# A change to a kernel

A Trainium2 kernel in raw Bass. Each change is traced through the code before it is run; then its result is given, and at the end why.

## The kernel

This version passes the check below. Parts that the changes do not touch are left out, as marked.

~~~python
from contextlib import ExitStack
import concourse.bass as bass
from concourse import mybir
F32 = mybir.dt.float32
I32 = mybir.dt.int32
BF16 = mybir.dt.bfloat16
ALU = mybir.AluOpType
ACT = mybir.ActivationFunctionType
AX_X = mybir.AxisListType.X
DVE = mybir.EngineType.DVE
PE = mybir.EngineType.PE
P = 128
N = 6250
E = 106250
D = 128
NB = -(-N // P)
NR = NB * P
NW = NR + P
G = 8
GE = G * P
T = -(-E // (2 * GE)) * 2 * G
NG = T // G
EP = T * P
R = 7
NI = NB // R
assert NI * R == NB and N < NR
F0 = 64
XC = F0 + 1
H = 8
# ... lines 30 to 35 left out
def load_values(nc, engine, ap, top):
    return nc.values_load_multi_w_load_instructions(
        ap, engines=(engine,), min_val=0, max_val=top, skip_runtime_bounds_check_because=IN_RANGE)[1]
class Space:
# ... lines 40 to 43 left out
    def __exit__(self, *a):
        for sem in self.sems:
            self.nc.sync.sem_clear(sem)
        return self.ctx.__exit__(*a)
    def sb(self, name, shape, dt=F32):
        return self.ctx.enter_context(self.nc.sbuf_tensor(f"{self.tag}_{name}", shape, dt))
    def ps(self, name, shape, dt=F32):
        return self.ctx.enter_context(self.nc.psum_tensor(f"{self.tag}_{name}", shape, dt))
    def sem(self, name):
# ... lines 53 to 64 stand in the diff
        (K.w_o1[:], A["L0_gnn_w_o1"]), (K.b_o1[:], A["L0_gnn_b_o1"].unsqueeze(1)),
        (K.w_o2[:], A["L0_gnn_w_o2"]), (K.b_o2[:], A["L0_gnn_b_o2"].unsqueeze(0)),
        (K.w1[:], A["L1_gnn_W"]), (K.b1[:], A["L1_gnn_b"].unsqueeze(0).broadcast_to([P, D])),
        (K.wqkv[:, 0:D], A["L2_gnn_Wq"]), (K.wqkv[:, D:2 * D], A["L2_gnn_Wk"]), (K.wqkv[:, 2 * D:], A["L2_gnn_Wv"]),
# ... lines 69 to 74 left out
        (K.wm1[:], A["L3_gnn_Wm1"]), (K.wm2[:], A["L3_gnn_Wm2"].rearrange("(m p) d -> p m d", p=P)),
    ]
    pairs += [(K.bn1[:, :, k], A[f"L3_gnn_{n}"].rearrange("(m p) -> p m", p=P)) for k, n in enumerate(("bm1", "g1", "b1", "m1", "v1"))]
    pairs += [(K.bn2[:, k, :], A[f"L3_gnn_{n}"].unsqueeze(0).broadcast_to([P, D])) for k, n in enumerate(("bm2", "g2", "b2", "m2", "v2"))]
# ... lines 79 to 84 stand in the diff
        @block.gpsimd
        def _(pool):
            nc.gpsimd.iota(K.lane[:], [[1, P]], base=0, channel_multiplier=0, allow_small_or_imprecise_dtypes=True)
            nc.gpsimd.iota(K.node_col[:], [[P, NB + 1]], base=0, channel_multiplier=1, allow_small_or_imprecise_dtypes=True)
            nc.gpsimd.memset(K.ident[:], 0.0).then_inc(made, 1)
            nc.gpsimd.memset(K.below[:], 1.0).then_inc(made, 1)
            nc.gpsimd.memset(K.above[:], 1.0).then_inc(made, 1)
            nc.gpsimd.memset(K.rep[:], 0.0).then_inc(made, 1)
            nc.gpsimd.memset(K.ones[:], 1.0)
            pool.wait_ge(made, 4)
            nc.gpsimd.affine_select(out=K.ident[:], in_=K.ident[:], compare_op=ALU.not_equal, fill=1.0, base=0,
                                    pattern=[[-1, P]], channel_multiplier=1).then_inc(made, 1)
            nc.gpsimd.affine_select(out=K.below[:], in_=K.below[:], compare_op=ALU.is_gt, fill=0.0, base=0,
                                    pattern=[[-1, P]], channel_multiplier=1).then_inc(made, 1)
            nc.gpsimd.affine_select(out=K.above[:], in_=K.above[:], compare_op=ALU.is_gt, fill=0.0, base=0,
                                    pattern=[[1, P]], channel_multiplier=-1).then_inc(made, 1)
            nc.gpsimd.affine_select(out=K.rep[:].rearrange("h (g d) -> h g d", g=H), in_=K.rep[:].rearrange("h (g d) -> h g d", g=H),
                                    compare_op=ALU.not_equal, fill=1.0, base=0,
                                    pattern=[[-1, H], [0, HD]], channel_multiplier=1).then_inc(made, 1)
# ... lines 104 to 109 stand in the diff
            nc.vector.tensor_single_scalar(K.key_i[:], K.src_i[:], 7, ALU.logical_shift_right).then_inc(tidy, 1)
            nc.vector.tensor_single_scalar(K.low_i[:], K.src_i[:], P - 1, ALU.bitwise_and).then_inc(tidy, 1)
            dve.wait_ge(tidy, 2)
            nc.vector.tensor_copy(K.src_hi[:], K.key_i[:]).then_inc(tidy, 1)
            nc.vector.tensor_copy(K.src_lo[:], K.low_i[:]).then_inc(tidy, 1)
            dve.wait_ge(tidy, 4)
            nc.vector.tensor_single_scalar(K.key_i[:], K.dst_i[:], 7, ALU.logical_shift_right).then_inc(tidy, 1)
            nc.vector.tensor_single_scalar(K.low_i[:], K.dst_i[:], P - 1, ALU.bitwise_and).then_inc(tidy, 1)
            dve.wait_ge(tidy, 6)
# ... lines 119 to 121 left out
def histograms(nc, K, s):
# ... lines 123 to 133 left out
    src_hot, dst_hot, part, free = s.sem("src_hot"), s.sem("dst_hot"), s.sem("part"), s.sem("free")
    summed, chain, off_done, root, zeroed = (s.sem(n) for n in ("summed", "chain", "off", "root", "zeroed"))
    def step(dve, ins, n):
        ins.then_inc(chain, 1)
        dve.wait_ge(chain, n)
    with nc.Block() as block:
        @block.vector
        def _(dve):
            nc.vector.memset(zero[:], 0.0).then_inc(zeroed, 1)
            with nc.vector.Fori(0, NG // 2) as i:
                for h in range(2):
                    cols = bass.ds(i * 2 * G + h * G, G)
# ... lines 146 to 170 left out
        def _(pe):
# ... lines 172 to 186 left out
            pe.wait_ge(chain, 3)
            nc.tensor.matmul(p_off[0:NB, 0:1], K.above[0:NB, 0:NB], upto[:, P - 1:P], start=True, stop=True).then_inc(off_done, 1)
        @block.scalar
# ... lines 190 to 195 stand in the diff
    mv_r = s.sb("mean_var_r", [P, R, 2])
    tick, have, aggregated, copied, chain, root = (s.sem(n) for n in ("tick", "have", "aggregated", "copied", "chain", "root"))
    with nc.Block() as block:
        @block.vector
        def _(dve):
            dve.sem_inc(copied, 1)
            with nc.vector.Fori(0, NI) as i:
                for r in range(R):
                    nc.vector.bn_stats(st[:, r, :], K.x[:, bass.ds(i * R + r, 1), :].rearrange("p a d -> p (a d)")).then_inc(have, 1)
                dve.wait_ge(copied, i + 1)
# ... lines 206 to 210 left out
                nc.vector.tensor_copy(mv[:, bass.ds(i * R, R), :], mv_r[:]).then_inc(copied, 1)
            dve.wait_ge(copied, NI + 1)
            nc.vector.tensor_scalar(K.rstd[:], mv[:, :, 1], LN_EPS, None, ALU.add).then_inc(chain, 1)
            dve.wait_ge(root, 1)
            nc.vector.reciprocal(K.rstd[:], K.sd[:]).then_inc(chain, 1)
            dve.wait_ge(chain, 2)
            nc.vector.scalar_tensor_tensor(out=K.shift[:], in0=mv[:, :, 0], scalar=-1.0, in1=K.rstd[:], op0=ALU.mult, op1=ALU.mult)
        @block.scalar
        def _(act):
            act.wait_ge(chain, 1)
            nc.scalar.activation(K.sd[:], K.rstd[:], ACT.Sqrt).then_inc(root, 1)
def normed(nc, K, act, i, to, tick):
    act.sem_inc(tick, 1)
    for r in range(R):
        ins = nc.scalar.activation(to[:, r, :], K.x[:, bass.ds(i * R + r, 1), :].rearrange("p a d -> p (a d)"), ACT.Relu,
                                   bias=K.shift[:, bass.ds(i * R + r, 1)], scale=K.rstd[:, bass.ds(i * R + r, 1)])
# ... lines 227 to 229 left out
def nodes_before_filter(nc, K, s):
    hs, hT = s.sb("h", [P, R, D]), s.sb("hT", [P, R, D])
    minus = s.sb("minus", [P, 1])
# ... lines 233 to 240 stand in the diff
            with nc.scalar.Fori(0, NI) as i:
                act.wait_ge(copied, i + 1)
                normed(nc, K, act, i, hs, tick).then_inc(h_ready, 1)
        @block.tensor
        def _(pe):
            pe.sem_inc(projected, 1)
            pe.wait_ge(filled, 1)
            nc.tensor.matmul(p_b[0:1, 0:F0], minus[0:F0, 0:1], K.w_f2[0:F0, :], start=True, stop=True)
            nc.tensor.matmul(p_b[0:1, D:2 * D], minus[:, 0:1], K.w_o2[:], start=True, stop=True).then_inc(biases, 1)
            with nc.tensor.Fori(0, NI) as i:
                pe.wait_ge(h_ready, i + 1)
                for r in range(R):
# ... lines 253 to 259 stand in the diff
                    mm = nc.tensor.matmul(y, K.ones[0:1, :], K.b_in[:], start=False, stop=True)
                mm.then_inc(projected, 1)
# ... lines 262 to 289 stand in the diff
    place = s.sb("place", [NB, 2 * G, P])
# ... lines 291 to 300 stand in the diff
    p_hiT = s.ps("p_hiT", [NB, GE], BF16)
    landed = [s.sem("landed0"), s.sem("landed1")]
    scattered = [s.sem("scattered0"), s.sem("scattered1")]
    (z_ready, sp_ready, w_ready, ws_ready, dhot_ready, hd_ready, hot_ready, hiT_ps, hiT_ready, new_ready, place_ready, first_ready,
# ... lines 305 to 336 stand in the diff
                    mm = nc.tensor.matmul(p_new[:, j % 4, :], oh_hi[:, h, j, :], oh_lo[:, h, j, :], start=True, stop=True)
                mm.then_inc(new_ready, 1)
            def turn(g, h):
# ... lines 340 to 342 left out
                for j in range(G):
                    tr = nc.tensor.transpose(p_hiT[:, j * P:(j + 1) * P], oh_hi[:, h, j, :], ident16[:])
                tr.then_inc(hiT_ps, 1)
            def group(g, h, loads, last):
                if not last:
                    filter_first(g + 1, 1 - h, loads)
                sources(g, h, 1)
                blk = load_values(nc, PE, K.dst_blk[0:1, bass.ds(g * G, G)], NB - 1)
                pe.wait_ge(dhot_ready, g + 1)
# ... lines 352 to 359 stand in the diff
                    pe.wait_ge(place_ready, 2 * g + c + 2)
                    pe.wait_ge(before_ready, 2 * g + c + 1)
# ... lines 362 to 374 stand in the diff
            filter_first(0, 0, 1)
            turn(0, 0)
# ... lines 377 to 379 left out
                    group(i * 2 + h, h, i + 1 + h, False)
            group(NG - 2, 0, NG // 2, False)
# ... lines 382 to 401 stand in the diff
                nc.scalar.copy(hiT[:, h, :], p_hiT[:]).then_inc(hiT_ready, 1)
# ... lines 403 to 413 stand in the diff
            softplus(0, 0)
            keep_turned(0, 0)
# ... lines 416 to 421 left out
        def _(dve):
            dve.sem_inc(place_ready, 1)
# ... lines 424 to 432 stand in the diff
                                        in1=K.src_hi[:, cols].unsqueeze(2).broadcast_to([P, G, NB]), op=ALU.is_equal)
# ... lines 434 to 448 stand in the diff
                    k = h * G + j
# ... lines 450 to 455 left out
                    ins = nc.vector.scalar_tensor_tensor(out=scrap[:, 0, h, j, :], in0=src_b[:, h, j * P:(j + 1) * P], scalar=K.src_f[:, bass.ds(g * G + j, 1)],
                                                         in1=K.below[:], op0=ALU.is_equal, op1=ALU.mult, accum_out=among[:, h, j:j + 1])
                if c == 1:
                    ins.then_inc(among_ready, 1)
            def positions(g, h, i, first):
                for c in range(2):
                    dve.wait_ge(first_ready, 2 * g + c + 5)
                    dve.sem_inc(tick, 1)
                    for j in range(4 * c, 4 * c + 4):
                        ins = nc.vector.scalar_tensor_tensor(out=scrap[:, 1, h, j, :], in0=K.lane[:, 0:P], scalar=K.src_lo[:, bass.ds(g * G + j, 1)],
                                                             in1=p_first[:, c, j % 4, :], op0=ALU.is_equal, op1=ALU.mult, accum_out=before[:, h, j:j + 1])
                    ins.then_inc(before_ready, 1)
# ... lines 468 to 476 left out
            def products(g, h):
# ... lines 478 to 480 left out
                nc.vector.tensor_mul(rows[:, h, :, 0:F0], p_hd[:], ws[:, h]).then_inc(rows_ready, 1)
            def group(i, h, first, last):
# ... lines 483 to 487 left out
                places(g, h, 0)
# ... lines 489 to 497 stand in the diff
                for h in range(2):
# ... lines 499 to 514 left out
def sum_by_source(nc, K, Dr, s):
# ... lines 516 to 518 left out
    landed = [s.sem("landed0"), s.sem("landed1")]
    numbered, hot_ready, summed, added, tick, noted, cleared = (s.sem(n) for n in ("numbered", "hot", "summed", "added", "tick", "noted", "cleared"))
    with nc.Block() as block:
        @block.sync
        def _(sp):
            with nc.sync.Fori(0, NG // 2) as i:
                for h in range(2):
                    g = i * 2 + h
                    sp.wait_ge(summed, 2 * g + 2)
                    nc.sync.sem_inc(tick, 1)
                    nc.sync.dma_start(rows[:, h], Dr.by_src0[bass.ds(g * GE, GE), :].rearrange("(j p) f -> p j f", p=P)).then_inc(landed[h], 16)
        @block.gpsimd
        def _(pool):
            nc.gpsimd.iota(K.node_row[:], [[1, NW]], base=0, channel_multiplier=0, allow_small_or_imprecise_dtypes=True).then_inc(numbered, 1)
            with nc.gpsimd.Fori(0, NG // 2) as i:
                for h in range(2):
                    g = i * 2 + h
                    pool.wait_ge(landed[h], i * 16 + 16)
                    pool.sem_inc(tick, 1)
                    nc.gpsimd.tensor_copy(K.srt_f[:, bass.ds(g * G, G)], rows[:, h, :, F0])
                    nc.gpsimd.tensor_copy(K.srt_i[0:1, bass.ds(g * G, G)], rows[0:1, h, :, F0]).then_inc(noted, 1)
        @block.vector
        def _(dve):
# ... lines 542 to 547 left out
            def one_hot(h, j, at):
                ins = nc.vector.tensor_scalar(hot[:, h, j, :], K.node_row[:, bass.ds(at[j], P)], rows[:, h, j, F0:XC], None, ALU.is_equal)
                if j % 4 == 3:
                    ins.then_inc(hot_ready, 1)
            def group(g, h, last):
# ... lines 553 to 557 left out
                at = first_nodes(g)
# ... lines 559 to 569 left out
            at = first_nodes(0)
# ... lines 571 to 591 left out
def sorted_row(nc, K, Dr, s):
    turned = s.sb("turned", [P, -(-T // P), P])
    p_t = s.ps("p_t", [P, -(-T // 512), 512])
    p_first = s.ps("p_first", [P, 2, 1024])
    t_ready, c_ready, f_ready, stored = s.sem("t"), s.sem("c"), s.sem("f"), s.sem("stored")
    chunks = [(c, min(P, T - c * P)) for c in range(-(-T // P))]
    with nc.Block() as block:
        @block.tensor
        def _(pe):
            for k, numbers in enumerate((K.srt_f, K.dst_f)):
                for c in range(0, T, 512):
                    n = min(512, T - c)
                    mm = nc.tensor.matmul(p_first[:, k, c:c + n], K.ones[0:1, :], numbers[0:1, c:c + n], start=True, stop=True)
                mm.then_inc(f_ready, 1)
            for c, n in chunks:
                nc.tensor.transpose(p_t[0:n, c // 4, c % 4 * P:(c % 4 + 1) * P], K.srt_f[:, c * P:c * P + n], K.ident[:]).then_inc(t_ready, 1)
        @block.vector
        def _(dve):
            nc.vector.tensor_single_scalar(K.srt_blk[:], K.srt_i[:], 7, ALU.logical_shift_right)
            for k, (numbers, within) in enumerate(((K.srt_f, K.srt_in), (K.dst_f, K.dst_in))):
                dve.wait_ge(f_ready, k + 1)
                nc.vector.tensor_sub(within[:], numbers[:], p_first[:, k, 0:T])
            dve.wait_ge(t_ready, len(chunks))
            for c, n in chunks:
                nc.vector.tensor_copy(turned[0:n, c, :], p_t[0:n, c // 4, c % 4 * P:(c % 4 + 1) * P]).then_inc(c_ready, 1)
        @block.sync
        def _(sp):
            for c, n in chunks:
                sp.wait_ge(c_ready, c + 1)
                nc.sync.dma_start(Dr.srt.rearrange("a (t p) -> (a t) p", p=P)[c * P:c * P + n, :], turned[0:n, c, :]).then_inc(stored, 16)
            sp.wait_ge(stored, 16 * len(chunks))
def nodes_after_filter(nc, K, s):
    C = R * P
    mag, low, re, ln = s.sb("mag", [D, C]), s.sb("low", [D, C]), s.sb("relu", [D, C]), s.sb("ln", [D, C])
    p_u, p_o = s.ps("p_u", [D, 2, 512]), s.ps("p_o", [P, 1024])
    u_ready, m_ready, e_ready, sp_ready, o_ready, added, tick = (s.sem(n) for n in ("u", "m", "e", "sp", "o", "added", "tick"))
# ... lines 628 to 658 left out
        def _(dve):
            dve.sem_inc(added, 1)
            with nc.vector.Fori(0, NI) as i:
                x = K.x[:, bass.ds(i * R, R), :]
                dve.wait_ge(o_ready, i + 2)
                nc.vector.tensor_tensor(out=x, in0=x, in1=p_o[:, 0:R * D].rearrange("p (r d) -> p r d", d=D), op=ALU.add).then_inc(added, 1)
def nodes_before_gcn(nc, K, Dr, s):
    hs, dh = s.sb("h", [P, R, D]), s.sb("dh", [P, R, D])
    p_t = s.ps("p_t", [P, 1024])
    h_ready, x_ready, dh_ready, turned, kept, stored, tick = (s.sem(n) for n in ("h", "x", "dh", "t", "kept", "stored", "tick"))
    with nc.Block() as block:
        @block.scalar
        def _(act):
            with nc.scalar.Fori(0, NI) as i:
                act.wait_ge(dh_ready, i + 1)
                normed(nc, K, act, i, hs, tick).then_inc(h_ready, 1)
# ... lines 675 to 690 left out
        def _(pe):
            with nc.tensor.Fori(0, NI) as i:
                pe.wait_ge(dh_ready, i + 2)
                pe.wait_ge(kept, i + 1)
                for r in range(R):
                    tr = nc.tensor.transpose(p_t[:, r * P:(r + 1) * P], dh[:, r, :], K.ident[:])
                tr.then_inc(turned, 1)
        @block.sync
        def _(sp):
            sp.sem_inc(stored, 16)
            with nc.sync.Fori(0, NI) as i:
                sp.wait_ge(dh_ready, i + 2)
                sp.sem_inc(tick, 1)
                nc.sync.dma_start(Dr.table.rearrange("(b p) d -> p b d", p=P)[:, bass.ds(i * R, R), :], dh[:]).then_inc(stored, 16)
            sp.wait_ge(stored, 16 * NI + 16)
# ... lines 706 to 711 left out
        aT = s.sb("attrT", [16, 2, GE])
        msg = s.sb("msg", [P, 2, G, D])
        p_msg = s.ps("p_msg", [P, 2, 4, D])
    loads = 2 if gine else 1
    landed = [s.sem("landed0"), s.sem("landed1")]
    fetched = [s.sem("fetched0"), s.sem("fetched1")]
    hot_ready, summed, added, tick, m_ready, msg_ready = (s.sem(n) for n in ("hot", "summed", "added", "tick", "m", "msg"))
# ... lines 719 to 731 left out
        def _(pool):
            with nc.gpsimd.Fori(0, NG // 2) as i:
                for h in range(2):
                    pool.wait_ge(landed[h], (i + 1) * 16 * loads)
                    pool.sem_inc(tick, 1)
                    for j in range(G):
                        nc.gpsimd.indirect_dma_start(rows[:, h, j, :], None, Dr.table, bass.IndirectOffsetOnAxis(idx[:, h, j:j + 1], 0)).then_inc(fetched[h], 16)
# ... lines 739 to 806 left out
    sums, t, z = s.sb("sums", [D, R * P]), s.sb("t", [P, R, D]), s.sb("z", [P, R, D])
    p_o = s.ps("p_o", [P, 1024])
    s_ready, o_ready, t_ready, z_ready, added, tick = (s.sem(n) for n in ("s", "o", "t", "z", "added", "tick"))
    with nc.Block() as block:
        @block.scalar
        def _(act):
            with nc.scalar.Fori(0, NI) as i:
                act.wait_ge(o_ready, i + 1)
                act.sem_inc(tick, 1)
                nc.scalar.copy(sums[:], K.acc[:, in_step(i)]).then_inc(s_ready, 1)
        @block.tensor
        def _(pe):
            pe.sem_inc(o_ready, 1)
            with nc.tensor.Fori(0, NI) as i:
                pe.wait_ge(s_ready, i + 1)
                pe.wait_ge(t_ready, i + 1)
                for r in range(R):
                    mm = nc.tensor.matmul(p_o[:, r * D:(r + 1) * D], sums[:, r * P:(r + 1) * P], K.w1[:], start=True, stop=True)
                mm.then_inc(o_ready, 1)
# ... lines 826 to 841 left out
    p_t, p_q, p_kv = s.ps("p_t", [P, 1024]), s.ps("p_q", [P, 4, D]), s.ps("p_kv", [P, 4, 2 * D])
    p_x = s.ps("p_x", [P, 512])
    h_ready, turned, copied, made, q_kept, kv_kept, tick, mixed = (s.sem(n) for n in ("h", "t", "copied", "made", "q", "kv", "tick", "mixed"))
    parts = [(0, 4), (4, 3)]
# ... lines 846 to 890 left out
    aT, dst_b = s.sb("attrT", [D, 2, GE]), s.sb("dst_b", [P, 2, GE], I32)
    dhot = s.sb("dst_hotT", [P, 2, G, 2, P])
# ... lines 893 to 895 left out
    landed = [s.sem("landed0"), s.sem("landed1")]
    scattered = [s.sem("scattered0"), s.sem("scattered1")]
    dhot_ready, kv_ready, copied, pos_ready, tick = (s.sem(n) for n in ("dhot", "kv", "copied", "pos", "tick"))
    with nc.Block() as block:
        @block.sync
        def _(sp):
            with nc.sync.Fori(0, NG // 2) as i:
                for h in range(2):
                    g = i * 2 + h
                    sp.wait_ge(kv_ready, 4 * g + 4)
                    sp.sem_inc(tick, 1)
                    nc.sync.dma_start(aT[:, h, :], A["attr128T"][:, bass.ds(g * GE, GE)]).then_inc(landed[h], 16)
                    nc.sync.dma_start(dst_b[:, h, :], A["dst_row"][:, bass.ds(g * GE, GE)].broadcast_to([P, GE])).then_inc(landed[h], 16)
# ... lines 909 to 981 left out
    p_q, p_t, p_a = s.ps("p_q", [P, 2, 4, D]), s.ps("p_t", [D, 2, 512]), s.ps("p_a", [H, 2, 512])
    landed = [s.sem("landed0"), s.sem("landed1")]
    stored = [s.sem("stored0"), s.sem("stored1")]
    shot_ready, q_ready, prod_ready, t_ready, prodT_ready, a_ready, logit_ready, tick = (s.sem(n) for n in ("shot", "q", "prod", "t", "prodT", "a", "logit", "tick"))
# ... lines 986 to 1071 left out
    row = s.sb("row", [1, 8, P])
    carry = s.sb("carry", [P, 2])
    p_row, p_col = s.ps("p_row", [1, 4, P]), s.ps("p_col", [P, 512])
    landed, chain, rows_ready, cols_ready, e_ready, stored = (s.sem(n) for n in ("landed", "chain", "rows", "cols", "e", "stored"))
# ... lines 1076 to 1079 left out
        def _(sp):
            nc.sync.dma_start(a[:], Dr.logitT.rearrange("h (c m) -> (h c) m", c=CH)).then_inc(landed, 16)
            for h in range(H):
                nc.sync.dma_start(src[h * CH:(h + 1) * CH, :], Dr.srt.rearrange("a (c m) -> (a c) m", c=CH)).then_inc(landed, 16)
            sp.wait_ge(e_ready, 1)
            nc.sync.dma_start(Dr.expT.rearrange("h (c m) -> (h c) m", c=CH), a[:]).then_inc(stored, 16)
            sp.wait_ge(stored, 16)
# ... lines 1087 to 1124 left out
        def _(pe):
            for back, (borders, carried) in enumerate(BORDERS):
                pe.wait_ge(chain, borders)
                for k in range(3):
                    nc.tensor.transpose(p_row[0:1, k, :], edge[:, k:k + 1], K.ident[:]).then_inc(rows_ready, 1)
                pe.wait_ge(chain, carried)
                nc.tensor.transpose(p_col[:, back:back + 1], row[0:1, SHUT, :], K.ident[0:1, 0:1]).then_inc(cols_ready, 1)
        @block.scalar
        def _(act):
            act.wait_ge(chain, LAST_STEP)
            nc.scalar.activation(a[:], a[:], ACT.Exp).then_inc(e_ready, 1)
# ... lines 1136 to 1143 left out
    landed = [s.sem("landed0"), s.sem("landed1")]
    t_ready, ex_ready, wv_ready, hot_ready, summed, added, tick, cleared = (
        s.sem(n) for n in ("t", "ex", "wv", "hot", "summed", "added", "tick", "cleared"))
    with nc.Block() as block:
        @block.sync
        def _(sp):
            with nc.sync.Fori(0, NG // 2) as i:
                for h in range(2):
                    g = i * 2 + h
                    sp.wait_ge(wv_ready, g + 1)
                    sp.sem_inc(tick, 1)
                    nc.sync.dma_start(vv[:, h], Dr.by_src2[bass.ds(g * GE, GE), D:2 * D].rearrange("(j p) f -> p j f", p=P)).then_inc(landed[h], 16)
                    nc.sync.dma_start(expT[:, h, :], Dr.expT[:, bass.ds(g * GE, GE)]).then_inc(landed[h], 16)
        @block.scalar
        def _(act):
            with nc.scalar.Fori(0, NG // 2) as i:
                for h in range(2):
                    g = i * 2 + h
                    act.wait_ge(t_ready, g + 1)
                    act.wait_ge(summed, 2 * g + 2)
                    nc.scalar.copy(ex[:, h].rearrange("p j h -> p (j h)"), p_ex[:, h, 0:G * H]).then_inc(ex_ready, 1)
# ... lines 1165 to 1231 left out
def nodes_after_attention(nc, K, s):
    C = R * P
# ... lines 1234 to 1236 left out
    p_t, p_v, p_d, p_o = s.ps("p_t", [P, 1024]), s.ps("p_v", [D, 2, 512]), s.ps("p_d", [D, 2, 512]), s.ps("p_o", [P, 1024])
    h_ready, turned, copied, v_ready, d_ready, diff_ready, o_ready, added, tick, g_ready, r_ready, m_ready = (
        s.sem(n) for n in ("h", "t", "copied", "v", "d", "diff", "o", "added", "tick", "g", "r", "m"))
    with nc.Block() as block:
        @block.scalar
        def _(act):
            with nc.scalar.Fori(0, NI) as i:
                act.wait_ge(copied, i + 1)
                act.wait_ge(added, i + 1)
                normed(nc, K, act, i, hs, tick).then_inc(h_ready, 1)
# ... lines 1247 to 1293 left out
def nodes_before_gine(nc, K, Dr, s):
    hs, tab = s.sb("h", [P, R, D]), s.sb("tab", [P, R, D])
    we1T, bc, bias, own = s.sb("we1T", [P, 2, 16]), s.sb("bc", [1, D]), s.sb("bias", [P, D]), s.sb("own", [P, 1])
    p_t, p_w, p_c = s.ps("p_t", [P, 1024]), s.ps("p_w", [P, 512]), s.ps("p_c", [P, 4, P])
    h_ready, tab_ready, turned, kept, stored, tick, w_ready, c_ready = (s.sem(n) for n in ("h", "tab", "t", "kept", "stored", "tick", "w", "c"))
    with nc.Block() as block:
        @block.scalar
        def _(act):
            with nc.scalar.Fori(0, NI) as i:
                act.wait_ge(tab_ready, i + 1)
                act.wait_ge(turned, i + 1)
                normed(nc, K, act, i, hs, tick).then_inc(h_ready, 1)
        @block.tensor
        def _(pe):
            pe.sem_inc(turned, 1)
            for m in range(2):
                tr = nc.tensor.transpose(p_w[:, m * 16:(m + 1) * 16], K.we1[:, m * P:(m + 1) * P], K.ident[0:16, 0:16])
# ... lines 1311 to 1319 left out
            with nc.tensor.Fori(0, NI) as i:
                pe.wait_ge(h_ready, i + 1)
                pe.wait_ge(kept, i + 1)
                for r in range(R):
                    tr = nc.tensor.transpose(p_t[:, r * P:(r + 1) * P], hs[:, r, :], K.ident[:])
# ... lines 1325 to 1346 left out
        def _(sp):
            sp.sem_inc(stored, 16)
            with nc.sync.Fori(0, NI) as i:
                sp.wait_ge(tab_ready, i + 2)
                sp.sem_inc(tick, 1)
                nc.sync.dma_start(Dr.table.rearrange("(b p) d -> p b d", p=P)[:, bass.ds(i * R, R), :], tab[:]).then_inc(stored, 16)
            sp.wait_ge(stored, 16 * NI + 16)
def nodes_after_gine(nc, K, out, s):
    C = R * P
# ... lines 1356 to 1361 left out
    chain, root, folded, u_ready, r_ready, o_ready, t_ready, y_ready, stored, tick, s_ready = (
        s.sem(n) for n in ("chain", "root", "folded", "u", "r", "o", "t", "y", "stored", "tick", "s"))
    z = s.sb("z", [P, R, D])
    with nc.Block() as block:
# ... lines 1366 to 1397 left out
        def _(act):
# ... lines 1399 to 1403 left out
            with nc.scalar.Fori(0, NI) as i:
                act.wait_ge(u_ready, i + 1)
                act.wait_ge(o_ready, i + 1)
                for m in range(2):
                    ins = nc.scalar.activation(act1[:, m, :], p_u[:, m, 0:C], ACT.Relu, bias=sh1[:, m:m + 1], scale=sc1[:, m:m + 1])
                ins.then_inc(r_ready, 1)
        @block.tensor
        def _(pe):
            pe.sem_inc(o_ready, 1)
            with nc.tensor.Fori(0, NI) as i:
# ... lines 1414 to 1420 left out
                pe.wait_ge(t_ready, i + 1)
# ... lines 1422 to 1426 left out
        def _(sp):
            sp.sem_inc(stored, 16)
            with nc.sync.Fori(0, NI) as i:
                sp.wait_ge(y_ready, i + 1)
                sp.sem_inc(tick, 1)
                nc.sync.dma_start(out.rearrange("(b p) d -> p b d", p=P)[:, bass.ds(i * R, R), :], y[:]).then_inc(stored, 16)
            sp.wait_ge(stored, 16 * NI + 16)
class Names:
    pass
def build(nc, A, out):
    K, Dr = Names(), Names()
# ... lines 1438 to 1443 stand in the diff
    with Space(nc, "k") as k:
        K.x = k.sb("x", [P, NB, D])
        K.src_f, K.ew = k.sb("src_f", [P, T]), k.sb("ew", [P, T])
        K.dst_f, K.dst_i = k.sb("dst_f", [P, T]), k.sb("dst_i", [P, T], I32)
        K.srt_f, K.srt_i, K.dst_blk = k.sb("srt_f", [P, T]), k.sb("srt_i", [1, T], I32), k.sb("dst_blk", [1, T], I32)
        K.srt_blk, K.pos, K.mix = k.sb("srt_blk", [1, T], I32), k.sb("pos", [P, T], I32), k.sb("mix", [D, H])
        K.lane, K.node_col = k.sb("lane", [P, P]), k.sb("node_col", [P, NB + 1])
        K.ident, K.ones, K.rep = k.sb("ident", [P, P]), k.sb("ones", [P, P]), k.sb("rep", [H, D])
# ... lines 1452 to 1459 stand in the diff
        K.w_exp, K.w_out = k.sb("w_exp", [H, H]), k.sb("w_out", [D, D])
        K.we1, K.be1, K.we2, K.be2 = k.sb("we1", [16, 2 * D]), k.sb("be1", [P, 2]), k.sb("we2", [P, 2, D]), k.sb("be2", [1, D])
        K.eps, K.wm1, K.wm2 = k.sb("eps", [P, 1]), k.sb("wm1", [D, 2 * D]), k.sb("wm2", [P, 2, D])
        K.bn1, K.bn2 = k.sb("bn1", [P, 2, 5]), k.sb("bn2", [P, 5, D])
        with Space(nc, "e") as e:
            K.src_i, K.key_i, K.low_i = e.sb("src_i", [P, T], I32), e.sb("key_i", [P, T], I32), e.sb("low_i", [P, T], I32)
            K.src_hi, K.src_lo, K.dst_hi, K.dst_lo = e.sb("src_hi", [P, T]), e.sb("src_lo", [P, T]), e.sb("dst_hi", [P, T]), e.sb("dst_lo", [P, T])
            K.below, K.above, K.place0 = e.sb("below", [P, P]), e.sb("above", [P, P]), e.sb("place0", [NB, P])
            with Space(nc, "setup") as s:
# ... lines 1469 to 1477 stand in the diff
                filter_edges(nc, K, Dr, A, s)
        with Space(nc, "w") as w:
            K.srt_in, K.dst_in = w.sb("srt_in", [P, T]), w.sb("dst_in", [P, T])
# ... lines 1481 to 1528 left out
SCRATCH = "Internal"
def kernel(**inputs):
# ... lines 1531 to 1535 left out
    def edges(v, fill):
# ... lines 1537 to 1539 left out
    src, dst, ew = edges(a.pop("src"), N), edges(a.pop("dst"), N), edges(a.pop("edge_weight"), 0)
# ... lines 1541 to 1550 left out
~~~

## The check

Each version is built for the chip and then run in the instruction-level simulator with its race detector on. The run must end, and the outputs must be finite and agree with the reference within bounds. A version can fail by a data race, a semaphore race, a deadlock, NaN or inf, wrong values, a read of memory that it has not written, or a refusal by the build. The simulator fills memory that was never written with NaN and refuses most reads of bytes that still belong to an earlier tile. The race detector takes semaphore waits and drains, with what follows from them, as order. Queue order serves between TensorE's matmuls and transposes, except in the row-tile case below; on another engine it does not order a compute instruction's write after an earlier compute instruction's read, whatever the distance. It also counts as data races, when nothing orders them, two engines on one PSUM bank and 32-partition quadrant, reads included; two matmuls from different row tiles of one tiling mode into one bank and quadrant; and two Pool instructions in which different Q7 cores both read or both write the same 16 partitions, the cores being counted from each operand's start partition. A wait on an engine's compute instruction covers its earlier compute instructions. Most reads of SBUF or PSUM bytes last written under another tensor's name are refused, padding included.

## Change 1, to the kernel above

~~~diff
--- before.py
+++ after.py
@@ -53,12 +53,12 @@
         self.sems.append(self.ctx.enter_context(self.nc.semaphore(f"{self.tag}_{name}")))
         return self.sems[-1]
 def setup(nc, A, K, s):
-    loaded, made, tidy = s.sem("loaded"), s.sem("made"), s.sem("tidy")
+    loaded, made, tidy, blank = s.sem("loaded"), s.sem("made"), s.sem("tidy"), s.sem("blank")
     pairs = [
         (K.x[:], A["x"].rearrange("(b p) d -> p b d", p=P)),
         (K.src_i[:], A["src"]), (K.dst_i[:], A["dst"]), (K.ew[:], A["ew"]),
         (K.w_in[:], A["L0_gnn_w_in"]), (K.b_in[:], A["L0_gnn_b_in"].unsqueeze(0)),
-        (K.w_f1[:, 0:F0], A["L0_gnn_w_f1"]), (K.w_f1[:, F0:2 * F0], A["L0_gnn_w_f1"]),
+        (K.w_f1[0:32, 0:F0], A["L0_gnn_w_f1"]), (K.w_f1[32:64, F0:2 * F0], A["L0_gnn_w_f1"]),
         (K.b_f1[0:F0, :], A["L0_gnn_b_f1"].unsqueeze(1)), (K.b_f1[F0:2 * F0, :], A["L0_gnn_b_f1"].unsqueeze(1)),
         (K.w_f2[0:F0, :], A["L0_gnn_w_f2"]), (K.w_f2[F0:2 * F0, :], A["L0_gnn_w_f2"]),
         (K.b_f2[:], A["L0_gnn_b_f2"].unsqueeze(0)),
@@ -79,6 +79,7 @@
     with nc.Block() as block:
         @block.sync
         def _(sp):
+            sp.wait_ge(blank, 1)
             for to, of in pairs:
                 with nc.allow_non_contiguous_dma("vectors of weights, once"):
                     sp.dma_start(to, of).then_inc(loaded, 16)
@@ -104,6 +105,7 @@
             pool.wait_ge(made, 8)
         @block.vector
         def _(dve):
+            nc.vector.memset(K.w_f1[:], 0.0).then_inc(blank, 1)
             dve.wait_ge(loaded, 16 * len(pairs))
             nc.vector.tensor_copy(K.src_f[:], K.src_i[:])
             nc.vector.tensor_copy(K.dst_f[:], K.dst_i[:])
@@ -190,6 +192,48 @@
         def _(act):
             act.wait_ge(chain, 5)
             nc.scalar.activation(K.root[:], K.root[:], ACT.Sqrt).then_inc(root, 1)
+def split3(nc, dve, of, parts, rest, done, n, tick):
+    nc.vector.tensor_copy(parts[0], of).then_inc(done, 1)
+    for k in (1, 2):
+        dve.wait_ge(done, n + 2 * k - 1)
+        dve.sem_inc(tick, 1)
+        nc.vector.tensor_tensor(out=rest, in0=of if k == 1 else rest, in1=parts[k - 1], op=ALU.subtract).then_inc(done, 1)
+        dve.wait_ge(done, n + 2 * k)
+        dve.sem_inc(tick, 1)
+        ins = nc.vector.tensor_copy(parts[k], rest).then_inc(done, 1)
+    return ins
+def rows_in_blocks(nc, K, s, numbers, blocks, row16):
+    chunks = [(c, min(P, T - c * P)) for c in range(-(-T // P))]
+    blk_f, low = s.sb("blocks", [1, T]), s.sb("in_block", [P, T])
+    turned = s.sb("turned", [P, len(chunks), P], BF16)
+    p_blk, p_t = s.ps("p_blk", [P, 1024]), s.ps("p_t", [P, -(-T // 512), 512])
+    f_ready, blk_ready, in_ready, t_ready, c_ready, stored = (s.sem(n) for n in ("f", "blk", "in", "t", "c", "stored"))
+    with nc.Block() as block:
+        @block.vector
+        def _(dve):
+            nc.vector.tensor_copy(blk_f[:], blocks[:]).then_inc(f_ready, 1)
+            dve.wait_ge(blk_ready, 1)
+            nc.vector.scalar_tensor_tensor(out=low[:], in0=p_blk[:, 0:T], scalar=-float(P), in1=numbers[:], op0=ALU.mult, op1=ALU.add).then_inc(in_ready, 1)
+            dve.wait_ge(t_ready, 1)
+            for c, n in chunks:
+                nc.vector.tensor_copy(turned[0:n, c, :], p_t[0:n, c // 4, c % 4 * P:(c % 4 + 1) * P]).then_inc(c_ready, 1)
+        @block.tensor
+        def _(pe):
+            pe.wait_ge(f_ready, 1)
+            for c in range(0, T, 512):
+                n = min(512, T - c)
+                mm = nc.tensor.matmul(p_blk[:, c:c + n], K.ones[0:1, :], blk_f[:, c:c + n], start=True, stop=True)
+            mm.then_inc(blk_ready, 1)
+            pe.wait_ge(in_ready, 1)
+            for c, n in chunks:
+                tr = nc.tensor.transpose(p_t[0:n, c // 4, c % 4 * P:(c % 4 + 1) * P], low[:, c * P:c * P + n], K.ident[:])
+            tr.then_inc(t_ready, 1)
+        @block.sync
+        def _(sp):
+            for c, n in chunks:
+                sp.wait_ge(c_ready, c + 1)
+                nc.sync.dma_start(row16.rearrange("a (t p) -> (a t) p", p=P)[c * P:c * P + n, :], turned[0:n, c, :]).then_inc(stored, 16)
+            sp.wait_ge(stored, 16 * len(chunks))
 def layer_norm_stats(nc, K, s):
     st = s.sb("stats", [P, R, 6])
     mv = s.sb("mean_var", [P, NB, 2])
@@ -233,8 +277,11 @@
     p_t = s.ps("p_t", [P, 1024])
     p_y = s.ps("p_y", [P, 512])
     p_b = s.ps("p_b", [1, 512])
-    h_ready, turned, copied, projected, kept, tick, biases, filled = (
-        s.sem(n) for n in ("h_ready", "turned", "copied", "projected", "kept", "tick", "biases", "filled"))
+    rest = s.sb("rest", [P, R, F0])
+    bias, bias_rest = s.sb("bias", [1, 4, F0]), s.sb("bias_rest", [1, 4, F0])
+    bias3 = s.sb("bias3", [1, 3, 4 * F0], BF16)
+    h_ready, turned, copied, projected, kept, tick, biases, filled, b_ready, b_split, moved = (
+        s.sem(n) for n in ("h_ready", "turned", "copied", "projected", "kept", "tick", "biases", "filled", "b", "b_split", "moved"))
     with nc.Block() as block:
         @block.scalar
         def _(act):
@@ -253,7 +300,7 @@
                     tr = nc.tensor.transpose(p_t[:, r * D:(r + 1) * D], hs[:, r, :], K.ident[:])
                 tr.then_inc(turned, 1)
                 pe.wait_ge(copied, i + 2)
-                pe.wait_ge(kept, i + 1)
+                pe.wait_ge(kept, i * 5 + 5)
                 for r in range(R):
                     y = p_y[:, r * F0:(r + 1) * F0]
                     nc.tensor.matmul(y, hT[:, r, :], K.w_in[:], start=True, stop=False)
@@ -262,28 +309,39 @@
         @block.vector
         def _(dve):
             dve.sem_inc(copied, 1)
-            dve.sem_inc(kept, 1)
+            dve.sem_inc(kept, 5)
             nc.vector.memset(minus[:], -LOG2).then_inc(filled, 1)
-            nc.vector.memset(K.h_in[:, NB:NB + 1, :], 0.0)
+            nc.vector.memset(K.b_f2g[:], 0.0)
+            nc.vector.memset(K.h_in[:, :, NB:NB + 1, :], 0.0)
             with nc.vector.Fori(0, NI) as i:
                 dve.wait_ge(turned, i + 1)
                 dve.wait_ge(projected, i + 1)
                 nc.vector.tensor_copy(hT[:].rearrange("p r d -> p (r d)"), p_t[:, 0:R * D]).then_inc(copied, 1)
                 dve.wait_ge(projected, i + 2)
                 dve.sem_inc(tick, 1)
-                nc.vector.tensor_copy(K.h_in[:, bass.ds(i * R, R), :], p_y[:, 0:R * F0].rearrange("p (r f) -> p r f", f=F0)).then_inc(kept, 1)
+                split3(nc, dve, p_y[:, 0:R * F0].rearrange("p (r f) -> p r f", f=F0), [K.h_in[:, m, bass.ds(i * R, R), :] for m in range(3)],
+                       rest[:], kept, i * 5 + 5, tick)
             dve.wait_ge(biases, 1)
-            nc.vector.tensor_add(K.b_f2g[:].rearrange("a (j f) -> a j f", f=F0), K.b_f2[:].unsqueeze(1).broadcast_to([1, G, F0]),
-                                 p_b[0:1, 0:F0].unsqueeze(1).broadcast_to([1, G, F0]))
             nc.vector.tensor_add(K.b_o2[:], K.b_o2[:], p_b[0:1, D:2 * D])
+            nc.vector.tensor_tensor(out=bias[:], in0=K.b_f2[:].unsqueeze(1).broadcast_to([1, 4, F0]),
+                                    in1=p_b[0:1, 0:F0].unsqueeze(1).broadcast_to([1, 4, F0]), op=ALU.add).then_inc(b_ready, 1)
+            dve.wait_ge(b_ready, 1)
+            split3(nc, dve, bias[:], [bias3[:, m, :].rearrange("a (j f) -> a j f", f=F0) for m in range(3)], bias_rest[:], b_split, 0, tick)
+        @block.sync
+        def _(sp):
+            sp.wait_ge(b_split, 5)
+            for m in range(3):
+                for at in (m, F0 + m):
+                    sp.dma_start(K.b_f2g[at:at + 1, :], bias3[:, m, :]).then_inc(moved, 16)
+            sp.wait_ge(moved, 96)
 def filter_edges(nc, K, Dr, A, s):
-    aT = s.sb("attrT", [32, 2, GE])
-    dst_b = s.sb("dst_b", [P, 2, GE], I32)
+    aT = s.sb("attrT", [64, 2, GE // 2])
+    dst_b = s.sb("dst_b", [P, 2, GE], BF16)
     src_b = s.sb("src_b", [P, 2, GE], I32)
-    mag, low = s.sb("mag", [P, GE]), s.sb("low", [P, GE])
-    sp = s.sb("softplus", [P, 2, GE])
+    mag, low, re, ln = (s.sb(n, [P, GE // 2]) for n in ("mag", "low", "relu", "ln"))
+    sp = s.sb("softplus", [P, 2, GE // 2])
     ws = s.sb("w_cut", [P, 2, G, F0])
-    dhot = s.sb("dst_hotT", [P, 2, G, 2, P])
+    dhot = s.sb("dst_hotT", [P, 2, 2, GE], BF16)
     oh_hi = s.sb("src_hi_hot", [P, 2, G, NB], BF16)
     oh_lo = s.sb("src_lo_hot", [P, 2, G, P], BF16)
     hiT = s.sb("src_hi_hotT", [NB, 2, GE])
@@ -291,10 +349,11 @@
     scrap = s.sb("scrap", [P, 2, 2, G, P], BF16)
     before, among = s.sb("before", [P, 2, G]), s.sb("among", [P, 2, G])
     ident16 = s.sb("ident16", [P, P], BF16)
+    ones16 = s.sb("ones16", [P, P], BF16)
     pos = s.sb("pos", [P, 2, G], I32)
     rows = s.sb("rows", [P, 2, G, XC])
-    p_z = s.ps("p_z", [P, 2, 512])
-    p_w = s.ps("p_w", [P, G, F0])
+    p_z = s.ps("p_z", [P, 512])
+    p_w = s.ps("p_w", [P, 2, G, F0])
     p_hd = s.ps("p_hd", [P, G, F0])
     p_first = s.ps("p_first", [P, 2, 4, P])
     p_new = s.ps("p_new", [NB, 4, P])
@@ -305,32 +364,33 @@
      pos_ready, rows_ready, summed, tick, chain, a_mag, a_exp, among_ready, before_ready, start16) = (
         s.sem(n) for n in ("z", "sp", "w", "ws", "dhot", "hd", "hot", "hiT_ps", "hiT", "new", "place", "first", "pos", "rows",
                            "summed", "tick", "chain", "mag", "exp", "among", "before", "start"))
+    ln_ready = s.sem("ln")
     with nc.Block() as block:
         @block.sync
         def _(sp_):
             with nc.sync.Fori(0, NG // 2) as i:
                 for h in range(2):
                     edges = bass.ds((i * 2 + h) * GE, GE)
-                    sp_.wait_ge(z_ready, 2 * (i * 2 + h) + 2)
+                    sp_.wait_ge(z_ready, i * 2 + h + 1)
                     nc.sync.sem_inc(tick, 1)
                     sp_.wait_ge(pos_ready, i * 2 + h + 1)
                     nc.sync.sem_inc(tick, 1)
-                    nc.sync.dma_start(aT[:, h, :], A["attr32T"][:, edges]).then_inc(landed[h], 16)
-                    nc.sync.dma_start(dst_b[:, h, :], A["dst_row"][:, edges].broadcast_to([P, GE])).then_inc(landed[h], 16)
+                    for c in range(2):
+                        nc.sync.dma_start(aT[32 * c:32 * c + 32, h, :], A["attr32T"][:, bass.ds((i * 2 + h) * GE + c * (GE // 2), GE // 2)]).then_inc(landed[h], 16)
+                    nc.sync.dma_start(dst_b[:, h, :], Dr.dst16[:, edges].broadcast_to([P, GE])).then_inc(landed[h], 16)
                     nc.sync.dma_start(src_b[:, h, :], A["src_row"][:, edges].broadcast_to([P, GE])).then_inc(landed[h], 16)
         @block.tensor
         def _(pe):
-            pe.sem_inc(z_ready, 4)
+            pe.sem_inc(z_ready, 2)
             pe.sem_inc(hd_ready, 2)
-            pe.sem_inc(w_ready, 2)
+            pe.sem_inc(w_ready, 4)
             pe.sem_inc(first_ready, 4)
             pe.sem_inc(new_ready, 4)
-            pe.wait_ge(start16, 1)
+            pe.wait_ge(start16, 3)
             def filter_first(g, h, loads):
-                pe.wait_ge(landed[h], loads * 48)
-                for c in range(2):
-                    pe.wait_ge(a_mag, 2 * g + c + 1)
-                    nc.tensor.matmul(p_z[:, c, :], K.w_f1[:], aT[:, h, c * 512:(c + 1) * 512], start=True, stop=True).then_inc(z_ready, 1)
+                pe.wait_ge(landed[h], loads * 64)
+                pe.wait_ge(a_mag, g + 1)
+                nc.tensor.matmul(p_z[:], K.w_f1[:], aT[:, h, :], start=True, stop=True).then_inc(z_ready, 1)
             def sources(g, h, c):
                 pe.wait_ge(place_ready, 2 * g + c + 1)
                 for j in range(4 * c, 4 * c + 4):
@@ -352,8 +412,10 @@
                 pe.wait_ge(rows_ready, g + 1)
                 pe.sem_inc(tick, 1)
                 for j in range(G):
-                    nc.tensor.matmul(p_hd[:, j, :], dhot[:, h, j, 0, :], K.h_in[:, bass.ds(blk[j], 1), :].rearrange("p a f -> p (a f)"), start=True, stop=False)
-                    mm = nc.tensor.matmul(p_hd[:, j, :], dhot[:, h, j, 1, :], K.h_in[:, bass.ds(blk[j] + 1, 1), :].rearrange("p a f -> p (a f)"), start=False, stop=True)
+                    for k in range(2):
+                        for m in range(3):
+                            mm = nc.tensor.matmul(p_hd[:, j, :], dhot[:, h, k, j * P:(j + 1) * P], K.h_in[:, m, bass.ds(blk[j] + k, 1), :].rearrange("p a f -> p (a f)"),
+                                                  start=(k + m == 0), stop=(k + m == 3))
                 mm.then_inc(hd_ready, 1)
                 pe.wait_ge(hiT_ready, g + 3)
                 for c in range(2):
@@ -362,13 +424,18 @@
                     for j in range(4 * c, 4 * c + 4):
                         mm = nc.tensor.matmul(p_first[:, c, j % 4, :], hiT[:, h, j * P:(j + 1) * P], place[:, h * G + j, :], start=True, stop=True)
                     mm.then_inc(first_ready, 1)
-                pe.wait_ge(sp_ready, g + 1)
+                pe.wait_ge(sp_ready, g + 2)
                 pe.wait_ge(ws_ready, g + 2)
                 pe.sem_inc(tick, 1)
-                nc.tensor.matmul(p_w[:].rearrange("p j f -> p (j f)"), K.ones[0:1, :], K.b_f2g[:], start=True, stop=False, skip_group_check=True)
-                for j in range(G):
-                    mm = nc.tensor.matmul(p_w[:, j, :], sp[:, h, j * P:(j + 1) * P], K.w_f2[:], start=False, stop=(j == G - 1), skip_group_check=True)
-                mm.then_inc(w_ready, 1)
+                for c in range(2):
+                    half = slice(c * F0, (c + 1) * F0)
+                    nc.tensor.matmul(p_w[:, c, 0:4, :].rearrange("p j f -> p (j f)"), ones16[half, :], K.b_f2g[half, :], start=True, stop=False, skip_group_check=True)
+                for j in range(4):
+                    for c in range(2):
+                        half = slice(c * F0, (c + 1) * F0)
+                        mm = nc.tensor.matmul(p_w[:, c, j, :], sp[half, h, j * P:(j + 1) * P], K.w_f2[half, :], start=False, stop=(j == 3), skip_group_check=True)
+                        if j == 3:
+                            mm.then_inc(w_ready, 1)
                 if not last:
                     turn(g + 1, 1 - h)
                     sources(g + 1, 1 - h, 0)
@@ -382,20 +449,18 @@
             group(NG - 1, 1, 0, True)
         @block.scalar
         def _(act):
-            act.sem_inc(a_mag, 2)
+            act.sem_inc(a_mag, 1)
             act.sem_inc(hiT_ready, 2)
             act.sem_inc(ws_ready, 2)
             def softplus(g, h):
-                act.wait_ge(w_ready, g + 1)
-                for c in range(2):
-                    cols = slice(c * 512, (c + 1) * 512)
-                    act.wait_ge(z_ready, 2 * g + c + 5)
-                    nc.scalar.activation(mag[F0:P, cols], p_z[F0:P, c, :], ACT.Abs, bias=K.b_f1[F0:P, :]).then_inc(chain, 1)
-                    nc.scalar.activation(sp[0:F0, h, cols], p_z[0:F0, c, :], ACT.Relu, bias=K.b_f1[0:F0, :]).then_inc(a_mag, 1)
-                act.wait_ge(chain, 2 * g + 2)
-                nc.scalar.activation(low[F0:P, :], mag[F0:P, :], ACT.Exp, scale=-1.0).then_inc(a_exp, 1)
+                act.wait_ge(z_ready, g + 3)
+                nc.scalar.activation(mag[:], p_z[:], ACT.Abs, bias=K.b_f1[:]).then_inc(chain, 1)
+                act.wait_ge(sp_ready, g + 1)
+                nc.scalar.activation(re[:], p_z[:], ACT.Relu, bias=K.b_f1[:]).then_inc(a_mag, 1)
+                act.wait_ge(chain, g + 1)
+                nc.scalar.activation(low[:], mag[:], ACT.Exp, scale=-1.0).then_inc(a_exp, 1)
                 act.wait_ge(a_exp, g + 1)
-                nc.scalar.activation(sp[F0:P, h, :], low[F0:P, :], ACT.Ln, bias=K.ones[F0:P, 0:1]).then_inc(sp_ready, 1)
+                nc.scalar.activation(ln[:], low[:], ACT.Ln, bias=K.ones[:, 0:1]).then_inc(ln_ready, 1)
             def keep_turned(g, h):
                 act.wait_ge(hiT_ps, g + 1)
                 act.wait_ge(first_ready, 2 * g + 2)
@@ -403,11 +468,11 @@
             def group(g, h, last):
                 if not last:
                     softplus(g + 1, 1 - h)
-                act.wait_ge(w_ready, g + 3)
+                act.wait_ge(w_ready, 2 * g + 6)
                 act.wait_ge(rows_ready, g + 1)
                 act.sem_inc(tick, 1)
                 for j in range(G):
-                    ins = nc.scalar.activation(ws[:, h, j, :], p_w[:, j, :], ACT.Copy, scale=K.ew[:, bass.ds(g * G + j, 1)])
+                    ins = nc.scalar.activation(ws[:, h, j, :], p_w[:, j // 4, j % 4, :], ACT.Copy, scale=K.ew[:, bass.ds(g * G + j, 1)])
                 ins.then_inc(ws_ready, 1)
                 if not last:
                     keep_turned(g + 1, 1 - h)
@@ -424,9 +489,11 @@
             dve.sem_inc(rows_ready, 1)
             dve.sem_inc(before_ready, 2)
             dve.sem_inc(pos_ready, 2)
+            dve.sem_inc(sp_ready, 1)
             nc.vector.tensor_copy(ident16[:], K.ident[:]).then_inc(start16, 1)
             nc.vector.tensor_copy(place[:, 0, :], K.place0[:]).then_inc(start16, 1)
-            dve.wait_ge(start16, 2)
+            nc.vector.tensor_copy(ones16[:], K.ones[:]).then_inc(start16, 1)
+            dve.wait_ge(start16, 3)
             def source_hots(g, h):
                 cols = bass.ds(g * G, G)
                 nc.vector.tensor_tensor(out=oh_hi[:, h], in0=K.lane[:, 0:NB].unsqueeze(1).broadcast_to([P, G, NB]),
@@ -434,15 +501,15 @@
                 nc.vector.tensor_tensor(out=oh_lo[:, h], in0=K.lane[:, 0:P].unsqueeze(1).broadcast_to([P, G, P]),
                                         in1=K.src_lo[:, cols].unsqueeze(2).broadcast_to([P, G, P]), op=ALU.is_equal).then_inc(hot_ready, 1)
             def destination_hots(g, h, loads):
-                blk = load_values(nc, DVE, K.dst_blk[0:1, bass.ds(g * G, G)], NB - 1)
-                dve.wait_ge(landed[h], loads * 48)
+                dve.wait_ge(landed[h], loads * 64)
                 dve.wait_ge(hd_ready, g + 1)
-                dve.sem_inc(tick, 1)
-                for j in range(G):
-                    for k in range(2):
-                        ins = nc.vector.tensor_scalar(dhot[:, h, j, k, :], dst_b[:, h, j * P:(j + 1) * P],
-                                                      K.node_col[:, bass.ds(blk[j] + k, 1)], None, ALU.is_equal)
+                for k in range(2):
+                    ins = nc.vector.tensor_scalar(dhot[:, h, k, :], dst_b[:, h, :], K.node_col[:, k:k + 1], None, ALU.is_equal)
                 ins.then_inc(dhot_ready, 1)
+            def softplus(g, h):
+                dve.wait_ge(ln_ready, g + 1)
+                dve.wait_ge(w_ready, 2 * g + 2)
+                nc.vector.tensor_add(sp[:, h, :], re[:], ln[:]).then_inc(sp_ready, 1)
             def places(g, h, c):
                 dve.wait_ge(new_ready, 2 * g + c + 5)
                 for j in range(4 * c, 4 * c + 4):
@@ -489,9 +556,11 @@
                 places(g, h, 1)
                 if not last:
                     destination_hots(g + 1, 1 - h, i + 1 + h)
+                    softplus(g + 1, 1 - h)
                 positions(g, h, i, first)
             source_hots(0, 0)
             destination_hots(0, 0, 1)
+            softplus(0, 0)
             for h in range(2):
                 group(0, h, True, False)
             with nc.vector.Fori(1, NG // 2 - 1) as i:
@@ -1438,6 +1507,8 @@
     Dr.by_src0 = nc.dram_tensor("by_src0", (EP, XC), F32, kind=SCRATCH).ap()
     Dr.by_src2 = nc.dram_tensor("by_src2", (EP, 2 * D), F32, kind=SCRATCH).ap()
     Dr.srt = nc.dram_tensor("srt", (1, EP), F32, kind=SCRATCH).ap()
+    Dr.dst16 = nc.dram_tensor("dst16", (1, EP), BF16, kind=SCRATCH).ap()
+    Dr.srt16 = nc.dram_tensor("srt16", (1, EP), BF16, kind=SCRATCH).ap()
     Dr.logitT = nc.dram_tensor("logitT", (H, EP), F32, kind=SCRATCH).ap()
     Dr.expT = nc.dram_tensor("expT", (H, EP), F32, kind=SCRATCH).ap()
     Dr.table = nc.dram_tensor("table", (NR, D), F32, kind=SCRATCH).ap()
@@ -1452,8 +1523,8 @@
         K.dinv, K.root = k.sb("dinv", [P, NB]), k.sb("root", [P, NB])
         K.rstd, K.sd, K.shift = k.sb("rstd", [P, NB]), k.sb("sd", [P, NB]), k.sb("shift", [P, NB])
         K.w_in, K.b_in = k.sb("w_in", [D, F0]), k.sb("b_in", [1, F0])
-        K.w_f1, K.b_f1 = k.sb("w_f1", [32, 2 * F0]), k.sb("b_f1", [2 * F0, 1])
-        K.w_f2, K.b_f2, K.b_f2g = k.sb("w_f2", [2 * F0, F0]), k.sb("b_f2", [1, F0]), k.sb("b_f2g", [1, G * F0])
+        K.w_f1, K.b_f1 = k.sb("w_f1", [64, 2 * F0]), k.sb("b_f1", [2 * F0, 1])
+        K.w_f2, K.b_f2, K.b_f2g = k.sb("w_f2", [2 * F0, F0]), k.sb("b_f2", [1, F0]), k.sb("b_f2g", [P, 4 * F0], BF16)
         K.w_o1, K.b_o1, K.w_o2, K.b_o2 = k.sb("w_o1", [F0, D]), k.sb("b_o1", [D, 1]), k.sb("w_o2", [D, D]), k.sb("b_o2", [1, D])
         K.w1, K.b1 = k.sb("w1", [D, D]), k.sb("b1", [P, D])
         K.wqkv, K.wekv = k.sb("wqkv", [D, 3 * D]), k.sb("wekv", [D, 2 * D])
@@ -1469,9 +1540,11 @@
                 setup(nc, A, K, s)
             with Space(nc, "hist") as s:
                 histograms(nc, K, s)
+            with Space(nc, "dstrow") as s:
+                rows_in_blocks(nc, K, s, K.dst_f, K.dst_blk, Dr.dst16)
             with Space(nc, "norm0") as s:
                 layer_norm_stats(nc, K, s)
-            K.h_in = e.sb("h_in", [P, NB + 1, F0])
+            K.h_in = e.sb("h_in", [P, 3, NB + 1, F0], BF16)
             with Space(nc, "nodes0") as s:
                 nodes_before_filter(nc, K, s)
             with Space(nc, "edges0") as s:
~~~

### Trace

1. The hunks in order.
- `setup`: new semaphore `blank`; `K.w_f1` becomes [64, 128] with two diagonal blocks, zeroed first by a Vector memset.
- New helpers `split3` and `rows_in_blocks` (PSUM `p_blk`, `p_t`; DRAM `dst16`).
- `nodes_before_filter`: `K.h_in` becomes three BF16 parts, `kept` counts by 5, and `b_f2g` is built from `bias3` by DMA.
- `filter_edges`, buffers: `aT` [64,2,512], BF16 `dst_b` and `dhot`, `p_z` one bank, `p_w` two banks, new `re`, `ln`, `ones16`, `ln_ready`.
- `filter_edges`, engines: Sync counts; PE `z`, `hd` and `w` matmuls; ACT `softplus`; a new DVE `softplus`; static `destination_hots`.
- `build`: DRAM `dst16` and `srt16`, the new shapes, and Space "dstrow" after "hist".

2. `setup`. Is `w_f1` written twice without order? The memset does `.then_inc(blank, 1)` and Sync runs `sp.wait_ge(blank, 1)` before any DMA. The number of pairs is unchanged, so `16 * len(pairs)` holds. Each old destination was [32, 64], and `[0:32, 0:F0]` and `[32:64, F0:2*F0]` are also [32, 64]. The off-diagonal blocks keep the zero.

3. `rows_in_blocks`. E=106250 and 2*GE=2048 give 52*16, so T=832, in 7 chunks, the last with n=64.
- `p_blk` takes matmuls of 512 and 320 columns, one bank each. DVE reads 0:832 after `blk_ready`.
- `low` is `numbers - 128*blk`. PE transposes it after `in_ready`, and one `t_ready` on the last transpose covers all seven.
- Each copy into `turned` increments `c_ready`. DMA c waits for c+1, and `stored` is awaited to 112. Rows 0..831 of `dst16` are all written.
- The sources `K.ones` and `K.dst_f` come from earlier Spaces. The write of `K.dst_blk` is in omitted lines; the printed code does not settle its place.
- Is BF16 exact? The two windows need 0..255, which 8 significant bits hold. A larger value rounds to 256 or more and matches neither window, as before.

4. `split3` in the node loop, with n=5i+5.
- Trip 0: the initial 5, copy →6, wait 6, subtract →7, wait 7, copy →8, wait 8, subtract →9, wait 9, copy →10.
- Trip 1 starts at n=10, so waiting for 11 includes the old final copy, the last reader of `rest`. That write after read is therefore ordered by a wait and not by the queue.
- The in-place second subtraction follows wait n+3, after `parts[1]` has been copied.
- PE waits for `kept` 5i+5. At trip 1 this is 10, after both DVE reads of `p_y`. Trip 48/7 arithmetic is NB=49, R=7, NI=7; the last wait on PE is 35 and the final count is 40.
- Each subtraction has at most one PSUM input. Three BF16 parts keep nearly all of an fp32 mantissa.

5. Bias. `bias` is written with `b_ready`, awaited, then split on `b_split` with n=0 up to 5. Sync waits for 5, which also covers the earlier DVE memset of `K.b_f2g`. Six DMAs write rows 0,1,2 and 64,65,66, and `moved` reaches 96. Each half of 64 rows thus sums to the bias over zeros. The input p_b has been complete since `biases`.

6. Loads in `filter_edges`. Four DMAs per slot give 64, matching `loads * 64` on PE and DVE. For group g, Sync waits for `z_ready` g+1; with an initial 2 this means z(g-2) is complete: g=0 and 1 pass at once, g=2 needs 3. `pos_ready` g+1 likewise guards `dst_b` and `src_b`. The tick still precedes the dynamic DMA.

7. `p_z`, now a single bank. PE for g waits for `a_mag` g+1; the initial 1 makes that softplus(g-1), and the increment on Relu covers Abs before it. ACT waits for `z_ready` g+3 = 2+(g+1). PE and ACT therefore alternate on the bank. Partitions 0:64 hold edges 0:512 and 64:128 hold the rest, which agrees with the two `aT` halves.

8. ACT scratch is single. Can a write overtake an earlier read?
- `mag`: Exp(g-1) was awaited through `a_exp`.
- `re` and `ln`: `sp_ready` g+1 with an initial 1 means the DVE add(g-1) is done.
- `low`: that add waited for `ln_ready` g, so Ln(g-1) has completed.
- `chain` and `a_exp` now count one per group, and waits of g+1 fit.
- Relu is earlier on ACT than Ln, so the DVE wait on `ln_ready` covers `re`. The sum relu(z)+ln(1+exp(-|z|)) is the softplus.

9. `sp` and `p_w`.
- DVE waits for `w_ready` 2g+2; an initial 4 and two per group mean w(g-2) is done, the last reader of slot h. PE waits for `sp_ready` g+2.
- `p_w` has 512 fp32 per c, so row tile 0:64 writes one bank and row tile 64:128 another. The Trainium skill, page PSUM, makes a collision of row tiles a matter of the same bank, so these do not collide.
- Is order across row tiles assumed? Both tiles increment `w_ready`, and ACT waits for 2g+6, which needs both. The next pair begins only after `ws_ready` g+3, following ACT's reads, so increments of two groups cannot mix.
- Each bank has one bias matmul with start=True and four accumulations into its own columns. ACT's `j // 4, j % 4` matches.

10. `dhot` and `p_hd`. The DVE write waits for `hd_ready` g+1, so hd(g-2) is done. All operands are BF16 and the output is fp32. The six matmuls start at k+m=0 and stop only at k=1, m=2. Block `blk + 1` reaches at most 49, zeroed by the memset. The tick removed here stood before dynamic operands; the new ones are static, like `hT` after two waits.

11. Deadlock? DVE in group g waits in softplus(g+1) for Ln(g+1).
- That needs filter_first(g+1), at the head of PE group g, before anything needing positions(g).
- ACT gets there after w(g-1), keep_turned(g) and rows_ready g, all fed by DVE work of group g-1 or earlier. It also needs `sp_ready` g+2, from DVE softplus(g), already issued.
- At the start DVE waits for Ln(0); PE needs `start16` 3, which DVE raised first, and a_mag 1; ACT needs `sp_ready` 1. No cycle. The last group skips the prefetch on all three engines.

12. Space. PSUM in `filter_edges`: 1+2+1+2+1+1 = 8 banks, as before with 2+1+1+2+1+1. SBUF there shrinks: `dhot` by 8 KiB, `sp`, `dst_b` and `aT` by 4 KiB each, against 6.4 KiB more for `h_in` and 0.25 KiB for `ones16`. `srt16` is only declared.

13. No fault is found. The riskiest new accesses are the single `re`, `ln` and `low`, closed by `act.wait_ge(sp_ready, g + 1)`, and the row-tiled `p_w`, closed by separate banks and `w_ready` 2g+6. Residual doubt lies in omitted lines that might still hold an old count. The forecast is a pass.

Verdict before the run: it passes the check (chance of passing: 84 in 100).

### Result

The version passed the check.

## Why change 1 passed

A near version failed with a data race:

~~~text
PsumBankConflict: PSUM bank conflict (core 0): PE WRITE(edges0_p_w) and the earlier PE WRITE(edges0_p_w) both use PSUM bank 1, partitions 0-31, and nothing orders them: the earlier instruction is PE instruction #1904 and engine PE is only synchronized with PE instructions through #1843. PSUM collision: two Tensor Engine matmuls from different row tiles (stationary operands at SBUF partitions 0 and 64, tiling mode 64x128) write the same PSUM bank quadrant (partitions 0-127 and 0-127) without ordering. The PE array runs different row tiles of one tiling mode concurrently; on trn2 this is NRT error 1004 (PSUM_COLLISION) at 4 or more fp32 columns per matmul and silently wrong sums at 1-2 columns [cut]
~~~

From that version to this one (the hunks that bear on the fault; 7 others are left out):

~~~diff
--- before.py
+++ after.py
@@ -348,9 +350,9 @@
     before, among = s.sb("before", [P, 2, G]), s.sb("among", [P, 2, G])
     ident16 = s.sb("ident16", [P, P], BF16)
-    ones16 = s.sb("ones16", [3, P], BF16)
+    ones16 = s.sb("ones16", [P, P], BF16)
     pos = s.sb("pos", [P, 2, G], I32)
     rows = s.sb("rows", [P, 2, G, XC])
     p_z = s.ps("p_z", [P, 512])
-    p_w = s.ps("p_w", [P, G, F0])
+    p_w = s.ps("p_w", [P, 2, G, F0])
     p_hd = s.ps("p_hd", [P, G, F0])
     p_first = s.ps("p_first", [P, 2, 4, P])
@@ -382,5 +384,5 @@
             pe.sem_inc(z_ready, 2)
             pe.sem_inc(hd_ready, 2)
-            pe.sem_inc(w_ready, 2)
+            pe.sem_inc(w_ready, 4)
             pe.sem_inc(first_ready, 4)
             pe.sem_inc(new_ready, 4)
@@ -426,9 +428,13 @@
                 pe.wait_ge(ws_ready, g + 2)
                 pe.sem_inc(tick, 1)
-                nc.tensor.matmul(p_w[:].rearrange("p j f -> p (j f)"), ones16[:], K.b_f2g[:], start=True, stop=False, skip_group_check=True)
-                for j in range(G):
-                    half = slice(j // 4 * F0, (j // 4 + 1) * F0)
-                    mm = nc.tensor.matmul(p_w[:, j, :], sp[half, h, j % 4 * P:(j % 4 + 1) * P], K.w_f2[half, :], start=False, stop=(j == G - 1), skip_group_check=True)
-                mm.then_inc(w_ready, 1)
+                for c in range(2):
+                    half = slice(c * F0, (c + 1) * F0)
+                    nc.tensor.matmul(p_w[:, c, 0:4, :].rearrange("p j f -> p (j f)"), ones16[half, :], K.b_f2g[half, :], start=True, stop=False, skip_group_check=True)
+                for j in range(4):
+                    for c in range(2):
+                        half = slice(c * F0, (c + 1) * F0)
+                        mm = nc.tensor.matmul(p_w[:, c, j, :], sp[half, h, j * P:(j + 1) * P], K.w_f2[half, :], start=False, stop=(j == 3), skip_group_check=True)
+                        if j == 3:
+                            mm.then_inc(w_ready, 1)
                 if not last:
                     turn(g + 1, 1 - h)
@@ -463,9 +469,9 @@
                 if not last:
                     softplus(g + 1, 1 - h)
-                act.wait_ge(w_ready, g + 3)
+                act.wait_ge(w_ready, 2 * g + 6)
                 act.wait_ge(rows_ready, g + 1)
                 act.sem_inc(tick, 1)
                 for j in range(G):
-                    ins = nc.scalar.activation(ws[:, h, j, :], p_w[:, j, :], ACT.Copy, scale=K.ew[:, bass.ds(g * G + j, 1)])
+                    ins = nc.scalar.activation(ws[:, h, j, :], p_w[:, j // 4, j % 4, :], ACT.Copy, scale=K.ew[:, bass.ds(g * G + j, 1)])
                 ins.then_inc(ws_ready, 1)
                 if not last:
~~~

The easiest place to break is `p_w`. The weight matmul now contracts 64 rows, `sp[half, ...]` with `K.w_f2[half, :]`, so its stationary operand starts at partition 0 or 64: two row tiles, which the PE array runs concurrently. The Trainium skill's PSUM page and the message give the same rule: different row tiles of one tiling mode may not write one bank and quadrant unordered.

This version declares `p_w` as `[P, 2, G, F0]`, 2 KiB per c and partition, and writes `p_w[:, c, j, :]`, so tile c stays in its own bank. The bias is split too: `ones16[half, :]` and `K.b_f2g[half, :]` open each bank from its own row tile, with the zeroed rows and the copies at `F0 + m` feeding the second half. Each tile raises `w_ready` once, and ACT waits for `2 * g + 6`, so both are complete before the banks are read or, through `ws_ready`, rewritten.

The near version held all eight blocks in one bank, `p_w[:, j, :]` of `[P, G, F0]`, and chose the half by `j // 4`. The message names two writes of `edges0_p_w`, row tiles 0 and 64, bank 1; likely the weight matmuls on either side of the switch at j = 4, since it names only one id of the pair.

On a chip. No chip run of this version is shown, and a pass in the simulator leaves that open.

The trace in hindsight. The forecast was right. Step 9 decided it: separate banks per row tile, and two `w_ready` increments per group with ACT waiting for both.

Step 12 is false in one figure, "6.4 KiB more for `h_in`": 3*50*64*2 is 19200 bytes against 12800, so 6.25 KiB more.

Step 3 leaned on left-out lines for `K.dst_blk`; the pass settles that doubt and the old counts in unprinted lines for the simulator only.

To carry over. When a change splits a matmul's contraction into partition halves, check that the row tiles starting at 0 and 64 write different PSUM banks, the bias matmul included, and that the reader waits for both tiles.
